# Cross-engine waits of the TensorE stream on the shared PSUM banks, and clamping of wait counts at the pipeline's ends, in a 16-step fused ViT tower kernel

A Trainium2 kernel in raw Bass, reviewed for correctness before it was run.

## The reference

~~~python
import numpy as np
import jax
import jax.numpy as jnp
def _softmax(x, axis=-1):
    return jax.nn.softmax(x, axis=axis)
def _gelu(x):
    return jax.nn.gelu(x, approximate=True)
def _silu(x):
    return jax.nn.silu(x)
def _sigmoid(x):
    return jax.nn.sigmoid(x)
def _layernorm(x, axis=-1, eps=1e-05):
    m = jnp.mean(x, axis=axis, keepdims=True)
    v = jnp.var(x, axis=axis, keepdims=True)
    return (x - m) / jnp.sqrt(v + eps)
def _scatter_add(tgt, idx, src, axis=0):
    return tgt.at[idx].add(src)
def _segment_sum(src, seg, n):
    return jax.ops.segment_sum(src, seg, n)
kernel_name = 'mk_vit_tower_d1_tok_img1024_r4_361add'
def setup_inputs(seed: int=0):
    np.random.seed(seed)
    _w = jnp.asarray
    def _rec_inputs():
        import jax
        import jax.numpy as jnp
        _rk = jax.random.key(seed)
        x = -7.10856e-05 + 0.999911 * jax.random.normal(jax.random.fold_in(_rk, 1), (16, 1, 1024, 256), jnp.float32)
        return x
    x = _rec_inputs()
    def _L0_tok_setup():
        import jax, jax.numpy as jnp
        import numpy as np
        B, T, X, D, H = (16, 1, 1024, 256, 128)
        key = jax.random.key(seed)
        k0, k1, k2 = jax.random.split(key, 3)
        s1 = 1.0 / np.sqrt(D)
        s2 = 1.0 / np.sqrt(H)
        return {'encoder_outputs': jax.random.normal(k0, (B, T, X, D), dtype=jnp.float32), 'W1': jax.random.uniform(k1, (D, H), minval=-s1, maxval=s1, dtype=jnp.float32), 'b1': jnp.zeros((H,), dtype=jnp.float32), 'W2': jax.random.uniform(k2, (H, 1), minval=-s2, maxval=s2, dtype=jnp.float32), 'b2': jnp.zeros((1,), dtype=jnp.float32)}
    _L0_tok_all = _L0_tok_setup()
    _L0_tok_in = {k: v for k, v in _L0_tok_all.items() if k in ('W1', 'b1', 'W2', 'b2')}
    del _L0_tok_all
    def _L0_attn_setup():
        import jax, jax.numpy as jnp
        import numpy as np
        T, B, D = (512, 8, 256)
        N_STATE, BLK = (256, 8)
        NB = N_STATE // BLK
        def _reference_tuple_inner(x, W_k, W_v, W_q):
            Tn, Bn, Dn = x.shape
            xf = x.reshape(Tn * Bn, Dn)
            k = (xf @ W_k.T).reshape(Tn, Bn, NB, BLK)
            v = (xf @ W_v.T).reshape(Tn, Bn, NB, BLK)
            q = (xf @ W_q.T).reshape(Tn, Bn, NB, BLK)
            S0 = jnp.zeros((Bn, NB, BLK, BLK), dtype=x.dtype)
            def step(S, kvq):
                k_t, v_t, q_t = kvq
                k_norm = k_t / (jnp.linalg.norm(k_t, axis=-1, keepdims=True) + 1e-06)
                retrieved = jnp.einsum('bnij,bnj->bni', S, k_norm)
                delta = v_t - retrieved
                S_new = jnp.tanh(S + jnp.einsum('bni,bnj->bnij', delta, k_norm))
                Sq = jnp.einsum('bnij,bnj->bni', S_new, q_t).reshape(Bn, NB * BLK)
                out = Sq * jax.nn.silu(Sq)
                return (S_new, out)
            S_final, outputs = jax.lax.scan(step, S0, (k, v, q))
            return (outputs, S_final)
        key = jax.random.key(seed)
        k1, k2, k3, k4 = jax.random.split(key, 4)
        scale = float(np.sqrt(2.0 / (N_STATE + D)))
        return {'x': jax.random.normal(k1, (T, B, D), dtype=jnp.float32), 'W_k': jax.random.normal(k2, (N_STATE, D), dtype=jnp.float32) * scale, 'W_v': jax.random.normal(k3, (N_STATE, D), dtype=jnp.float32) * scale, 'W_q': jax.random.normal(k4, (N_STATE, D), dtype=jnp.float32) * scale}
    _L0_attn_all = _L0_attn_setup()
    _L0_attn_in = {k: v for k, v in _L0_attn_all.items() if k in ('W_k', 'W_v', 'W_q')}
    del _L0_attn_all
    def _L0_ffn_setup():
        import jax, jax.numpy as jnp
        import numpy as np
        NUM_GEMMS = 8
        HIDDEN = 256
        INTER = 1024
        key = jax.random.key(seed)
        k_x, k_w1, k_b1, k_w2, k_b2 = jax.random.split(key, 5)
        x = jax.random.normal(k_x, (8, 512, HIDDEN), dtype=jnp.float32)
        s1 = 1.0 / np.sqrt(HIDDEN)
        s2 = 1.0 / np.sqrt(INTER)
        W1 = jax.random.uniform(k_w1, (NUM_GEMMS, INTER, HIDDEN), jnp.float32, -s1, s1)
        b1 = jax.random.uniform(k_b1, (NUM_GEMMS, INTER), jnp.float32, -s1, s1)
        W2 = jax.random.uniform(k_w2, (NUM_GEMMS, HIDDEN, INTER), jnp.float32, -s2, s2)
        b2 = jax.random.uniform(k_b2, (NUM_GEMMS, HIDDEN), jnp.float32, -s2, s2)
        return {'x': x, 'W1': W1, 'b1': b1, 'W2': W2, 'b2': b2}
    _L0_ffn_all = _L0_ffn_setup()
    _L0_ffn_in = {k: v for k, v in _L0_ffn_all.items() if k in ('W1', 'b1', 'W2', 'b2')}
    del _L0_ffn_all
    return {'x': x, 'L0_tok_W1': _L0_tok_in['W1'], 'L0_tok_b1': _L0_tok_in['b1'], 'L0_tok_W2': _L0_tok_in['W2'], 'L0_tok_b2': _L0_tok_in['b2'], 'L0_attn_W_k': _L0_attn_in['W_k'], 'L0_attn_W_v': _L0_attn_in['W_v'], 'L0_attn_W_q': _L0_attn_in['W_q'], 'L0_ffn_W1': _L0_ffn_in['W1'], 'L0_ffn_b1': _L0_ffn_in['b1'], 'L0_ffn_W2': _L0_ffn_in['W2'], 'L0_ffn_b2': _L0_ffn_in['b2']}
def reference(x, L0_tok_W1, L0_tok_b1, L0_tok_W2, L0_tok_b2, L0_attn_W_k, L0_attn_W_v, L0_attn_W_q, L0_ffn_W1, L0_ffn_b1, L0_ffn_W2, L0_ffn_b2):
    import jax
    import jax.numpy as jnp
    def _L0_tok_ref(encoder_outputs, W1, b1, W2, b2):
        import jax, jax.numpy as jnp
        import numpy as np
        B, T, X, D, H = (16, 1, 1024, 256, 128)
        h = jnp.tanh(encoder_outputs @ W1 + b1)
        energy = h @ W2 + b2
        energy = jnp.transpose(energy, (0, 3, 2, 1))
        weights = jax.nn.softmax(jnp.squeeze(energy, -1), axis=1)
        out = (encoder_outputs * weights[..., None]).sum(axis=1)
        return out
    def _L0_attn_ref(x, W_k, W_v, W_q):
        import jax, jax.numpy as jnp
        import numpy as np
        T, B, D = (512, 8, 256)
        N_STATE, BLK = (256, 8)
        NB = N_STATE // BLK
        def _reference_tuple_inner(x, W_k, W_v, W_q):
            Tn, Bn, Dn = x.shape
            xf = x.reshape(Tn * Bn, Dn)
            k = (xf @ W_k.T).reshape(Tn, Bn, NB, BLK)
            v = (xf @ W_v.T).reshape(Tn, Bn, NB, BLK)
            q = (xf @ W_q.T).reshape(Tn, Bn, NB, BLK)
            S0 = jnp.zeros((Bn, NB, BLK, BLK), dtype=x.dtype)
            def step(S, kvq):
                k_t, v_t, q_t = kvq
                k_norm = k_t / (jnp.linalg.norm(k_t, axis=-1, keepdims=True) + 1e-06)
                retrieved = jnp.einsum('bnij,bnj->bni', S, k_norm)
                delta = v_t - retrieved
                S_new = jnp.tanh(S + jnp.einsum('bni,bnj->bnij', delta, k_norm))
                Sq = jnp.einsum('bnij,bnj->bni', S_new, q_t).reshape(Bn, NB * BLK)
                out = Sq * jax.nn.silu(Sq)
                return (S_new, out)
            S_final, outputs = jax.lax.scan(step, S0, (k, v, q))
            return (outputs, S_final)
        return _reference_tuple_inner(x, W_k, W_v, W_q)[0]
    def _L0_ffn_ref(x, W1, b1, W2, b2):
        import jax, jax.numpy as jnp
        import numpy as np
        NUM_GEMMS = 8
        HIDDEN = 256
        INTER = 1024
        orig_shape = x.shape
        token_num = int(np.prod(orig_shape[:-1]))
        m = token_num // NUM_GEMMS
        xg = x.reshape(NUM_GEMMS, m, HIDDEN)
        h1 = jnp.einsum('gmh,goh->gmo', xg, W1) + b1[:, None, :]
        h2 = jnp.einsum('gmo,gho->gmh', h1, W2) + b2[:, None, :]
        return h2.reshape(orig_shape)
    h = _L0_tok_ref(x, L0_tok_W1, L0_tok_b1, L0_tok_W2, L0_tok_b2)
    h = h + _L0_attn_ref(_layernorm(h, axis=-1), L0_attn_W_k, L0_attn_W_v, L0_attn_W_q)
    h = h + _L0_ffn_ref(_layernorm(h, axis=-1), L0_ffn_W1, L0_ffn_b1, L0_ffn_W2, L0_ffn_b2)
    return h
_drawn_inputs = setup_inputs
def setup_inputs(seed=0):
    import zlib
    import numpy as np
    out = dict(_drawn_inputs(seed))
    spreads = {'L0_tok_b1': (0.0, 0.1)}
    factors = {'L0_ffn_b1': 5.905, 'L0_ffn_b2': 6.78}
    for name, (base, spread) in spreads.items():
        noise = np.random.default_rng([zlib.crc32(name.encode()), seed]).standard_normal(out[name].shape)
        drawn = base * np.exp(spread * noise) if base else spread * noise
        out[name] = jnp.asarray(drawn.astype(out[name].dtype))
    for name, factor in factors.items():
        out[name] = (out[name] * factor).astype(out[name].dtype)
    return out
~~~

## The kernel before

This version failed with a data race:

~~~text
PsumBankConflict: PSUM bank conflict (core 0): Activation READ(frt_b) and the earlier PE WRITE(frt_b) both use PSUM bank 7, partitions 0-31, and nothing orders them: the earlier instruction is PE instruction #8 and engine Activation is only synchronized with PE instructions through #2. Two engines may not access one 2048-byte PSUM bank within the same 32-partition quadrant at the same time, reads included and whether or not their bytes overlap (here partitions 0-127 on PE and 0-127 on Activation): the bank is one single-ported RAM per partition and the hardware does not arbitrate. On trn2 the NEFF runs to completion and NRT reports TRAINIUM_NC_ERROR_TYPE_PSUM_COLLISION (NRT_EXEC_COMPLETED_WITH_ERR, code 1004), a colliding read can return corrupted data and a colliding Activation or DVE write is mostly dropped; measured for every pairing of a PE write, an Activation read or write and a DVE read or write in one block, clean across quadrants and across banks. Order the two with a semaphore wait, or put them on different banks. (neuron-cc's scheduler fences such pairs, in a pass concourse does not run; Tile serializes the accesses to each PSUM bank.)
Prior Instruction I-1850 :  PE Matmult out=[dt.float32@frt_b_set:[[512, 128], [1, 128]]] in=[dt.float32@xt_in_set+896:[[2048, 128], [1, 128]], dt.float32@tw1_set+128:[[256, 128], [1, 128]]] start_tensor_calc=False stop_tensor_calc=True tile_size=(128, 128) tile_position=(0, 0)  update:S[tok_ready]++1
[cut]
~~~

~~~python
import concourse.bass as bass
from concourse import mybir
from contextlib import ExitStack
STEPS, BATCH, DIM = 16, 1024, 256
HIDDEN = 128
BLOCKS, BLK = 32, 8
GROUPS, INTER = 8, 1024
LN_EPS, NORM_EPS = 1e-5, 1e-6
P = 128
KT = DIM // P
SLOTS = STEPS * BATCH // P
LANES = BATCH // P
PER_GROUP = SLOTS // GROUPS
QUAD = 4
PLANE = BLOCKS * BLK
STATE = BLK * PLANE
HALF = STATE // 2
OT = INTER // P
L_TOK = 18
L_XW = 12
L_KEY = 7
L_RET = 2
L_DEL = 1
L_UPD = 0
L_QRY = -1
L_OUT = -2
L_FFN = -7
FIRST_TURN, LAST_TURN = -L_TOK - QUAD, SLOTS - 1 - L_FFN
LOOP_FROM = 10
LOOP_TURNS = 16
LOOP_COUNT = (SLOTS - L_TOK - QUAD - LOOP_FROM) // LOOP_TURNS
LOOP_TO = LOOP_FROM + LOOP_COUNT * LOOP_TURNS
def vit_tower_kernel(nc, x_rows, x_cols, tok_w1, tok_b1, tok_w2, tok_b2, w_k, w_q, w_v,
                     ffn_w1, ffn_b1, ffn_w2, ffn_b2, out):
    f32 = mybir.dt.float32
    i32 = mybir.dt.int32
    ALU = mybir.AluOpType
    ACT = mybir.ActivationFunctionType
    AX = mybir.AxisListType
    ctx = ExitStack()
    with ctx:
        def sb(name, shape, dt=f32):
            return ctx.enter_context(nc.sbuf_tensor(name, shape, dt))
        def pb(name, shape):
            return ctx.enter_context(nc.psum_tensor(name, shape, f32))
        def sem(name):
            return ctx.enter_context(nc.semaphore(name))
        state = sb("state", [P, LANES, STATE])
        ret_prod = sb("ret_prod", [P, STATE])
        out_prod = sb("out_prod", [P, STATE])
        xt_in = sb("xt_in", [P, 2, QUAD, KT, P])
        x_in = sb("x_in", [P, 2, QUAD, DIM])
        xw = sb("xw", [P, 16, DIM])
        xn = sb("xn", [P, 2, DIM])
        xnT = sb("xnT", [P, 16, KT, P])
        key = sb("key", [P, 8, DIM])
        key_sq = sb("key_sq", [P, 2, DIM])
        nkey = sb("nkey", [P, 4, DIM])
        deltaT = sb("deltaT", [P, 2, KT, P])
        silu = sb("silu", [P, 2, DIM])
        outT = sb("outT", [P, 2, KT, P])
        h2 = sb("h2", [P, 8, DIM])
        xn2 = sb("xn2", [P, 2, DIM])
        xn2T = sb("xn2T", [P, 2, KT, P])
        y = sb("y", [P, 4, DIM])
        th = sb("th", [P, QUAD, P])
        w1g = sb("w1g", [P, OT, DIM])
        w2g = sb("w2g", [P, OT, DIM])
        b1g = sb("b1g", [P, OT])
        b2g = sb("b2g", [P, KT])
        wc = sb("wc", [P, KT, DIM])
        bc = sb("bc", [P, KT, P])
        wk_s = sb("wk_s", [P, KT, DIM])
        wq_s = sb("wq_s", [P, KT, DIM])
        wv_s = sb("wv_s", [P, KT, DIM])
        tw1 = sb("tw1", [P, KT, HIDDEN])
        tb1 = sb("tb1", [P, 1])
        tw2 = sb("tw2", [P, 1])
        tb2 = sb("tb2", [P, 1])
        ident = sb("ident", [P, P])
        eul = sb("eul", [P, QUAD])
        mone = sb("mone", [P, QUAD])
        mhalf = sb("mhalf", [P, QUAD])
        energy = sb("energy", [P, QUAD])
        sm = sb("sm", [P, 3, QUAD])
        weight = sb("weight", [P, 2, QUAD])
        raw1 = sb("raw1", [P, 2, 6])
        raw2 = sb("raw2", [P, 2, 6])
        stat1 = sb("stat1", [P, 2, QUAD, 2])
        stat2 = sb("stat2", [P, 2, QUAD, 2])
        ve1 = sb("ve1", [P, QUAD])
        ve2 = sb("ve2", [P, QUAD])
        mr1 = sb("mr1", [P, QUAD])
        mr2 = sb("mr2", [P, QUAD])
        rstd1 = sb("rstd1", [P, 2, QUAD])
        rstd2 = sb("rstd2", [P, 2, QUAD])
        shift1 = sb("shift1", [P, 2, QUAD])
        shift2 = sb("shift2", [P, 2, QUAD])
        QB = QUAD * BLOCKS
        sumsq = sb("sumsq", [P, 2, QB])
        seed_i = sb("seed_i", [P, QB], i32)
        root = sb("root", [P, 3, QB])
        nt = sb("nt", [P, 6, QB])
        nnorm = sb("nnorm", [P, QB])
        nrecip = sb("nrecip", [P, 2, QB])
        warm = sb("warm", [P, 1])
        upd = pb("upd", [P, STATE])
        del_b = pb("del_b", [P, 512])
        qry_b = pb("qry_b", [P, 512])
        rec_b = pb("rec_b", [P, 512])
        frt_b = pb("frt_b", [P, 512])
        setup_in = sem("setup_in")
        ident_ok = sem("ident_ok")
        state_zero = sem("state_zero")
        warm_ok = sem("warm_ok")
        xt_loaded = [sem("xt_loaded0"), sem("xt_loaded1")]
        x_loaded = [sem("x_loaded0"), sem("x_loaded1")]
        group_in = sem("group_in")
        stored = [sem(f"stored{i}") for i in range(4)]
        tok_ready = sem("tok_ready")
        th_ready = sem("th_ready")
        en_ready = sem("en_ready")
        e_ready = sem("e_ready")
        sm_step = sem("sm_step")
        xw_ready = sem("xw_ready")
        raw1_ok = sem("raw1_ok")
        stat1_ok = sem("stat1_ok")
        ln1_step = sem("ln1_step")
        xn_ready = sem("xn_ready")
        tr_ready = sem("tr_ready")
        xnT_ready = sem("xnT_ready")
        xn2T_ready = sem("xn2T_ready")
        key_b_ready = sem("key_b_ready")
        key_ready = sem("key_ready")
        ksq_ready = sem("ksq_ready")
        sumsq_ok = sem("sumsq_ok")
        seed_sh = sem("seed_sh")
        seed_ok = sem("seed_ok")
        newt = sem("newt")
        NEWT = 12
        nrec_ok = sem("nrec_ok")
        nkey_ok = sem("nkey_ok")
        ret_done = sem("ret_done")
        dT_ready = sem("dT_ready")
        dT_out = sem("dT_out")
        del_ready = sem("del_ready")
        outer_done = sem("outer_done")
        sum_done = sem("sum_done")
        state_new = sem("state_new")
        qry_ready = sem("qry_ready")
        outp_done = sem("outp_done")
        sqT_ready = sem("sqT_ready")
        silu_ready = sem("silu_ready")
        outT_ready = sem("outT_ready")
        ik_ready = sem("ik_ready")
        h2_ready = sem("h2_ready")
        raw2_ok = sem("raw2_ok")
        stat2_ok = sem("stat2_ok")
        ln2_step = sem("ln2_step")
        xn2_ready = sem("xn2_ready")
        y_ready = sem("y_ready")
        wc_b_ready = sem("wc_b_ready")
        wc_ready = sem("wc_ready")
        bc_b_ready = sem("bc_b_ready")
        bc_ready = sem("bc_ready")
        gp_past = sem("gp_past")
        dve_past = sem("dve_past")
        block = ctx.enter_context(nc.Block())
        SETUP_DMAS = 8
        class Turn:
            def __init__(self, it, n):
                self.it, self.n, self.static = it, n, isinstance(it, int)
            def has(self, lead):
                return not self.static or 0 <= self.n + lead < SLOTS
            def slot(self, lead):
                return self.n + lead
            def wait(self, eng, s, lead, per=1, part=None):
                c = per * (self.n + lead) + (per if part is None else part)
                self._wait(eng, s, per * 16, c)
            def quad(self, lead):
                n = self.n + lead
                return n // QUAD if n % QUAD == 0 and self.has(lead) else None
            def wait_quad(self, eng, s, q, per, part):
                c = per * q + part
                self._wait(eng, s, per * 4, c)
            def _wait(self, eng, s, per_turn, c):
                assert self.static or c >= 0
                if c > 0 or not self.static:
                    eng.wait_ge(s, per_turn * self.it + c)
        def run(eng, turn):
            for n in range(FIRST_TURN, LOOP_FROM):
                turn(Turn(0, n))
            with eng.Fori(0, LOOP_COUNT) as it:
                for n in range(LOOP_FROM, LOOP_FROM + LOOP_TURNS):
                    turn(Turn(it, n))
            for n in range(LOOP_TO, LAST_TURN + 1):
                turn(Turn(0, n))
        def planes(ap):
            return ap.rearrange("p (j n i) -> p j n i", n=BLOCKS, i=BLK)
        @block.sync
        def _(sp):
            sp.dma_start(tw1[:], tok_w1).then_inc(setup_in, 16)
            sp.dma_start(tb1[:], tok_b1).then_inc(setup_in, 16)
            sp.dma_start(tw2[:], tok_w2).then_inc(setup_in, 16)
            sp.dma_start(tb2[:], tok_b2.broadcast_to([P, 1])).then_inc(setup_in, 16)
            def load_group(g):
                sp.dma_start(w1g[:], ffn_w1[g]).then_inc(group_in, 16)
                sp.dma_start(w2g[:], ffn_w2[g]).then_inc(group_in, 16)
                sp.dma_start(b1g[:], ffn_b1[g]).then_inc(group_in, 16)
                sp.dma_start(b2g[:], ffn_b2[g]).then_inc(group_in, 16)
            def turn(t):
                q = t.quad(L_TOK + QUAD)
                if q is not None:
                    t.wait(sp, tok_ready, L_TOK - 1)
                    sp.dma_start(xt_in[:, q % 2], x_cols[4 * t.it + q]).then_inc(xt_loaded[q % 2], 16)
                if t.n == FIRST_TURN:
                    sp.dma_start(wk_s[:], w_k).then_inc(setup_in, 16)
                    sp.dma_start(wq_s[:], w_q).then_inc(setup_in, 16)
                    sp.dma_start(wv_s[:], w_v).then_inc(setup_in, 16)
                    load_group(0)
                q = t.quad(L_XW + QUAD)
                if q is not None:
                    t.wait(sp, xw_ready, L_XW - 1)
                    sp.dma_start(x_in[:, q % 2], x_rows[4 * t.it + q]).then_inc(x_loaded[q % 2], 16)
                if (t.n - 8) % 16 == 0 and t.has(L_FFN + PER_GROUP - 1):
                    g = (t.n - 8) // 16 + 1
                    if not t.static or 1 <= g < GROUPS:
                        sp.wait_ge(bc_ready, 2 * t.it + 2 * g)
                        load_group(t.it + g)
                if t.has(L_FFN):
                    s = t.slot(L_FFN)
                    t.wait(sp, y_ready, L_FFN)
                    sp.dma_start(out[16 * t.it + s], y[:, s % 4]).then_inc(stored[s % 4], 16)
            run(sp, turn)
            for i in range(4):
                sp.wait_ge(stored[i], 16 * SLOTS // 4)
        @block.gpsimd
        def _(gp):
            nc.gpsimd.memset(ident[:], 0.0).then_inc(ident_ok, 1)
            gp.wait_ge(ident_ok, 1)
            nc.gpsimd.affine_select(out=ident[:], in_=ident[:], compare_op=ALU.not_equal, fill=1.0, base=0,
                                    pattern=[[-1, P]], channel_multiplier=1).then_inc(ident_ok, 1)
            nc.gpsimd.memset(eul[:], 2.718281828459045).then_inc(ident_ok, 1)
            nc.gpsimd.memset(mone[:], -1.0).then_inc(ident_ok, 1)
            nc.gpsimd.memset(mhalf[:], -0.5).then_inc(ident_ok, 1)
            for b in range(LANES):
                nc.gpsimd.memset(state[:, b], 0.0).then_inc(state_zero, 1)
            gp.wait_ge(ident_ok, 5)
            gp.wait_ge(state_zero, LANES)
            def rstd(t, q, stat, ve, mr, r, sh, steps, stat_ok, used, lead):
                t.wait(gp, stat_ok, lead + QUAD - 1)
                t.wait(gp, used, lead - QUAD - 1)
                b = q % 2
                gp.sem_inc(gp_past, 1)
                nc.gpsimd.tensor_scalar(ve[:], stat[:, b, :, 1], 1.0, LN_EPS, ALU.mult, ALU.add).then_inc(steps, 1)
                t.wait_quad(gp, steps, q, 4, 1)
                nc.gpsimd.tensor_tensor(r[:, b], ve[:], mhalf[:], ALU.pow).then_inc(steps, 1)
                t.wait_quad(gp, steps, q, 4, 2)
                nc.gpsimd.tensor_tensor(mr[:], stat[:, b, :, 0], r[:, b], ALU.mult).then_inc(steps, 1)
                t.wait_quad(gp, steps, q, 4, 3)
                gp.sem_inc(gp_past, 1)
                nc.gpsimd.tensor_scalar(sh[:, b], mr[:], -1.0, 0.0, ALU.mult, ALU.add).then_inc(steps, 1)
            def softmax(t, q):
                t.wait_quad(gp, e_ready, q, 1, 1)
                t.wait(gp, xw_ready, L_XW + 1 - QUAD - 1)
                b = q % 2
                nc.gpsimd.tensor_tensor(sm[:, 0], energy[:], energy[:], ALU.subtract).then_inc(sm_step, 1)
                t.wait_quad(gp, sm_step, q, 4, 1)
                nc.gpsimd.tensor_tensor(sm[:, 1], eul[:], sm[:, 0], ALU.pow).then_inc(sm_step, 1)
                t.wait_quad(gp, sm_step, q, 4, 2)
                nc.gpsimd.tensor_tensor(sm[:, 2], sm[:, 1], mone[:], ALU.pow).then_inc(sm_step, 1)
                t.wait_quad(gp, sm_step, q, 4, 3)
                nc.gpsimd.tensor_tensor(weight[:, b], sm[:, 1], sm[:, 2], ALU.mult).then_inc(sm_step, 1)
            def key_norm(t, q):
                b = q % 2
                s = sumsq[:, b]
                k = [0]
                tt, ts = nc.gpsimd.tensor_tensor, nc.gpsimd.tensor_scalar
                def step(op, dst, *args):
                    if op is ts:
                        gp.sem_inc(gp_past, 1)
                    op(dst, *args).then_inc(newt, 1)
                    k[0] += 1
                    if k[0] < NEWT:
                        t.wait_quad(gp, newt, q, NEWT, k[0])
                t.wait_quad(gp, seed_ok, q, 1, 1)
                step(tt, nt[:, 0], root[:, 0], root[:, 0], ALU.mult)
                step(tt, nt[:, 1], nt[:, 0], s, ALU.mult)
                step(ts, nt[:, 2], nt[:, 1], 0.375, -1.25, ALU.mult, ALU.add)
                step(tt, nt[:, 3], nt[:, 2], nt[:, 1], ALU.mult)
                step(ts, nt[:, 2], nt[:, 3], 1.0, 1.875, ALU.mult, ALU.add)
                step(tt, root[:, 1], root[:, 0], nt[:, 2], ALU.mult)
                step(tt, nt[:, 0], root[:, 1], root[:, 1], ALU.mult)
                step(tt, nt[:, 1], nt[:, 0], s, ALU.mult)
                step(ts, nt[:, 2], nt[:, 1], -0.5, 1.5, ALU.mult, ALU.add)
                step(tt, root[:, 2], root[:, 1], nt[:, 2], ALU.mult)
                step(tt, nt[:, 4], root[:, 2], s, ALU.mult)
                t.wait_quad(gp, nrec_ok, q - 1, 1, 1)
                step(ts, nnorm[:], nt[:, 4], -1.0, -NORM_EPS, ALU.mult, ALU.add)
                assert k[0] == NEWT
            def turn(t):
                q = t.quad(L_KEY - 4)
                if q is not None:
                    key_norm(t, q)
                q = t.quad(L_XW + 1)
                if q is not None:
                    softmax(t, q)
                q = t.quad(L_KEY + 1)
                if q is not None:
                    rstd(t, q, stat1, ve1, mr1, rstd1, shift1, ln1_step, stat1_ok, xn_ready, L_KEY + 1)
                q = t.quad(L_FFN + 1)
                if q is not None:
                    rstd(t, q, stat2, ve2, mr2, rstd2, shift2, ln2_step, stat2_ok, xn2_ready, L_FFN + 1)
                if t.has(L_RET):
                    m = t.slot(L_RET)
                    q = m // QUAD
                    t.wait_quad(gp, nrec_ok, q, 1, 1)
                    t.wait(gp, key_ready, L_RET)
                    t.wait(gp, outer_done, L_RET - 4, per=2)
                    nc.gpsimd.tensor_tensor(
                        nkey[:, m % 4].rearrange("p (j n) -> p j n", n=BLOCKS),
                        key[:, m % 8].rearrange("p (j n) -> p j n", n=BLOCKS),
                        nrecip[:, q % 2, (m % QUAD) * BLOCKS:(m % QUAD + 1) * BLOCKS].unsqueeze(1)
                        .broadcast_to([P, BLK, BLOCKS]), ALU.mult).then_inc(nkey_ok, 1)
                    t.wait(gp, nkey_ok, L_RET)
                    t.wait(gp, dT_ready, L_RET - 1)
                    for half in range(2):
                        t.wait(gp, state_new, L_RET - LANES, per=2, part=half + 1)
                        lo = half * HALF
                        nk = nkey[:, m % 4, half * P:(half + 1) * P]
                        nc.gpsimd.tensor_tensor(
                            ret_prod[:, lo:lo + HALF].rearrange("p (c i) -> p c i", i=BLK),
                            state[:, m % LANES, lo:lo + HALF].rearrange("p (c i) -> p c i", i=BLK),
                            nk.unsqueeze(2).broadcast_to([P, P, BLK]), ALU.mult).then_inc(ret_done, 1)
            run(gp, turn)
        @block.tensor
        def _(pe):
            mm = nc.tensor.matmul
            def tr(dst, src, start=False, stop=False):
                return mm(dst, src, ident[:], start=start, stop=stop, is_transpose=True, skip_group_check=True)
            def plane_sums(prod, dst, done, t, lead, start):
                for j in range(BLK):
                    if j % (BLK // 2) == 0:
                        t.wait(pe, done, lead, per=2, part=j // (BLK // 2) + 1)
                    for h in range(KT):
                        col = j * PLANE + h * P
                        last = tr(dst[:, h * P:(h + 1) * P], prod[:, col:col + P],
                                  start=start and j == 0 and h == 0, stop=(j == BLK - 1))
                return last
            def turn(t):
                new_group = t.slot(L_FFN) % PER_GROUP == 0 and t.has(L_FFN)
                g = t.slot(L_FFN) // PER_GROUP
                if new_group:
                    pe.wait_ge(group_in, 64 * t.it + 64 * (g + 1))
                    t.wait(pe, ksq_ready, L_KEY - 1)
                    for k in range(KT):
                        for o in range(OT):
                            last = mm(frt_b[:, k * DIM:(k + 1) * DIM], w1g[:, o, k * P:(k + 1) * P], w2g[:, o, :],
                                      start=(k == 0 and o == 0), stop=(o == OT - 1), skip_group_check=True)
                    last.then_inc(wc_b_ready, 1)
                if t.has(L_QRY):
                    s = t.slot(L_QRY)
                    t.wait(pe, outp_done, L_QRY - 1, per=2)
                    for k in range(KT):
                        last = mm(qry_b[:, 0:DIM], xnT[:, s % 16, k, :], wq_s[:, k, :], start=(k == 0),
                                  stop=(k == KT - 1))
                    last.then_inc(qry_ready, 1)
                if t.has(L_DEL):
                    s = t.slot(L_DEL)
                    t.wait(pe, h2_ready, L_OUT - 1)
                    t.wait(pe, y_ready, L_FFN - 1)
                    for h in range(KT):
                        for k in range(KT):
                            mm(rec_b[:, h * P:(h + 1) * P], wv_s[:, k, h * P:(h + 1) * P], xnT[:, s % 16, k, :],
                               start=(h == 0 and k == 0), stop=False, skip_group_check=True)
                    plane_sums(ret_prod, rec_b, ret_done, t, L_DEL, start=False).then_inc(dT_ready, 1)
                if new_group:
                    pe.wait_ge(wc_ready, t.it + g + 1)
                    for h in range(KT):
                        for o in range(OT):
                            last = mm(frt_b[:, h:h + 1], w2g[:, o, h * P:(h + 1) * P], b1g[:, o:o + 1],
                                      start=(h == 0 and o == 0), stop=(o == OT - 1), skip_group_check=True)
                    last.then_inc(bc_b_ready, 1)
                q = t.n + L_TOK - QUAD
                quad_over = q % QUAD == 0 and t.has(L_TOK - QUAD)
                if quad_over or t.has(L_TOK):
                    if t.n == -L_TOK:
                        pe.wait_ge(setup_in, 16 * 7)
                        pe.wait_ge(ident_ok, 2)
                    t.wait(pe, ksq_ready, L_KEY - 1)
                    if new_group:
                        pe.wait_ge(bc_ready, 2 * t.it + 2 * (g + 1))
                opened = False
                if quad_over:
                    t.wait(pe, th_ready, L_TOK - 1)
                    for i in range(QUAD):
                        last = mm(frt_b[:, P + i:P + i + 1], th[:, i, :], tw2[:], start=(i == 0), stop=True,
                                  skip_group_check=True)
                        opened = True
                    last.then_inc(en_ready, 1)
                if t.has(L_TOK):
                    s = t.slot(L_TOK)
                    if s % QUAD == 0:
                        pe.wait_ge(xt_loaded[s // QUAD % 2], 32 * t.it + 16 * (s // QUAD // 2 + 1))
                    for k in range(KT):
                        last = mm(frt_b[:, 0:P], tw1[:, k, :], xt_in[:, s // QUAD % 2, s % QUAD, k, :],
                                  start=(k == 0 and not opened), stop=(k == KT - 1), skip_group_check=True)
                    last.then_inc(tok_ready, 1)
                if t.has(L_OUT):
                    t.wait(pe, dT_out, L_DEL)
                    plane_sums(out_prod, rec_b, outp_done, t, L_OUT, start=True).then_inc(sqT_ready, 1)
                if t.has(L_DEL):
                    s = t.slot(L_DEL)
                    t.wait(pe, dT_out, L_DEL)
                    t.wait(pe, outer_done, L_DEL - 1, per=2)
                    for h in range(KT):
                        last = tr(del_b[:, h * P:(h + 1) * P], deltaT[:, s % 2, h, :], start=(h == 0), stop=True)
                    last.then_inc(del_ready, 1)
                if t.has(L_KEY) or t.has(L_FFN):
                    t.wait(pe, th_ready, L_TOK) if t.has(L_TOK) else None
                    if quad_over:
                        pe.wait_ge(e_ready, 4 * t.it + q // QUAD + 1)
                    if t.has(L_KEY):
                        s = t.slot(L_KEY)
                        t.wait(pe, xn_ready, L_KEY)
                        for k in range(KT):
                            last = tr(frt_b[:, k * P:(k + 1) * P], xn[:, s % 2, k * P:(k + 1) * P],
                                      start=(k == 0), stop=True)
                    if t.has(L_FFN):
                        s = t.slot(L_FFN)
                        t.wait(pe, xn2_ready, L_FFN)
                        for k in range(KT):
                            last = tr(frt_b[:, DIM + k * P:DIM + (k + 1) * P], xn2[:, s % 2, k * P:(k + 1) * P],
                                      start=(k == 0 and not t.has(L_KEY)), stop=True)
                    last.then_inc(tr_ready, 1)
                if t.has(L_KEY):
                    s = t.slot(L_KEY)
                    t.wait(pe, xnT_ready, L_KEY)
                    if t.has(L_FFN):
                        t.wait(pe, xn2T_ready, L_FFN)
                    for k in range(KT):
                        last = mm(frt_b[:, 0:DIM], xnT[:, s % 16, k, :], wk_s[:, k, :], start=(k == 0),
                                  stop=(k == KT - 1))
                    last.then_inc(key_b_ready, 1)
                if t.has(L_OUT) or t.has(L_FFN):
                    if t.has(L_OUT):
                        s = t.slot(L_OUT)
                        t.wait(pe, outT_ready, L_OUT)
                        for h in range(KT):
                            last = tr(rec_b[:, h * P:(h + 1) * P], outT[:, s % 2, h, :], start=(h == 0), stop=True)
                    if t.has(L_FFN):
                        s = t.slot(L_FFN)
                        if not t.has(L_OUT):
                            t.wait(pe, y_ready, L_FFN - 1)
                            t.wait(pe, h2_ready, L_OUT - 1) if t.has(L_OUT - 1) else None
                        t.wait(pe, xn2T_ready, L_FFN)
                        if new_group:
                            pe.wait_ge(bc_ready, 2 * t.it + 2 * (g + 1))
                        for k in range(KT):
                            mm(rec_b[:, DIM:2 * DIM], xn2T[:, s % 2, k, :], wc[:, k, :],
                               start=(k == 0 and not t.has(L_OUT)), stop=False, skip_group_check=True)
                        for h in range(KT):
                            last = tr(rec_b[:, DIM + h * P:DIM + (h + 1) * P], bc[:, h, :], stop=True)
                    last.then_inc(ik_ready, 1)
            run(pe, turn)
        @block.scalar
        def _(act):
            fn = nc.scalar.activation
            act.wait_ge(ident_ok, 2)
            fn(warm[:], ident[:, 0:1], ACT.Silu).then_inc(warm_ok, 1)
            def turn(t):
                if t.has(L_XW):
                    s = t.slot(L_XW)
                    qp = s // QUAD % 2
                    if s % QUAD == 0:
                        act.wait_ge(x_loaded[qp], 32 * t.it + 16 * (s // QUAD // 2 + 1))
                        t.wait_quad(act, sm_step, s // QUAD, 4, 4)
                    t.wait(act, h2_ready, L_XW - 16)
                    t.wait(act, stat1_ok, L_XW - 16)
                    fn(xw[:, s % 16], x_in[:, qp, s % QUAD], ACT.Copy,
                       scale=weight[:, qp, s % QUAD:s % QUAD + 1]).then_inc(xw_ready, 1)
                if t.has(L_KEY):
                    s = t.slot(L_KEY)
                    qp = s // QUAD % 2
                    t.wait_quad(act, ln1_step, s // QUAD, 4, 4)
                    fn(xn[:, s % 2], xw[:, s % 16], ACT.Identity, scale=rstd1[:, qp, s % QUAD:s % QUAD + 1],
                       bias=shift1[:, qp, s % QUAD:s % QUAD + 1]).then_inc(xn_ready, 1)
                if t.has(L_FFN):
                    s = t.slot(L_FFN)
                    qp = s // QUAD % 2
                    t.wait_quad(act, ln2_step, s // QUAD, 4, 4)
                    fn(xn2[:, s % 2], h2[:, s % 8], ACT.Identity, scale=rstd2[:, qp, s % QUAD:s % QUAD + 1],
                       bias=shift2[:, qp, s % QUAD:s % QUAD + 1]).then_inc(xn2_ready, 1)
                new_group = t.slot(L_FFN) % PER_GROUP == 0 and t.has(L_FFN)
                g = t.slot(L_FFN) // PER_GROUP
                if new_group:
                    act.wait_ge(wc_b_ready, t.it + g + 1)
                    fn(wc[:].rearrange("p k d -> p (k d)"), frt_b[:], ACT.Copy).then_inc(wc_ready, 1)
                if t.has(L_DEL):
                    s = t.slot(L_DEL)
                    t.wait(act, dT_ready, L_DEL)
                    t.wait(act, del_ready, L_DEL - 2)
                    fn(deltaT[:, s % 2].rearrange("p h b -> p (h b)"), rec_b[:, 0:DIM], ACT.Copy).then_inc(dT_out, 1)
                if new_group:
                    act.wait_ge(bc_b_ready, t.it + g + 1)
                    for h in range(KT):
                        fn(bc[:, h, :], frt_b[:, h:h + 1].broadcast_to([P, P]), ACT.Identity,
                           bias=b2g[:, h:h + 1]).then_inc(bc_ready, 1)
                q = t.n + L_TOK - QUAD
                if q % QUAD == 0 and t.has(L_TOK - QUAD):
                    if t.n + L_TOK == QUAD:
                        act.wait_ge(setup_in, 16 * 7)
                    act.wait_ge(en_ready, 4 * t.it + q // QUAD + 1)
                    t.wait_quad(act, sm_step, q // QUAD - 1, 4, 4)
                    if t.has(L_TOK):
                        t.wait(act, tok_ready, L_TOK)
                    fn(energy[:], frt_b[:, P:P + QUAD], ACT.Identity, bias=tb2[:]).then_inc(e_ready, 1)
                if t.has(L_TOK):
                    s = t.slot(L_TOK)
                    if t.n + L_TOK == 0:
                        act.wait_ge(setup_in, 16 * 7)
                    t.wait(act, tok_ready, L_TOK)
                    fn(th[:, s % QUAD], frt_b[:, 0:P], ACT.Tanh, bias=tb1[:]).then_inc(th_ready, 1)
                if t.has(L_OUT):
                    s = t.slot(L_OUT)
                    t.wait(act, sqT_ready, L_OUT)
                    fn(silu[:, s % 2], rec_b[:, 0:DIM], ACT.Silu).then_inc(silu_ready, 1)
                if t.has(L_KEY) or t.has(L_FFN):
                    act.wait_ge(tr_ready, 16 * t.it + t.n + L_KEY + 1)
                    if t.has(L_KEY):
                        s = t.slot(L_KEY)
                        t.wait(act, qry_ready, L_KEY - 16)
                        fn(xnT[:, s % 16].rearrange("p k b -> p (k b)"), frt_b[:, 0:DIM],
                           ACT.Copy).then_inc(xnT_ready, 1)
                    if t.has(L_FFN):
                        s = t.slot(L_FFN)
                        fn(xn2T[:, s % 2].rearrange("p k b -> p (k b)"), frt_b[:, DIM:2 * DIM],
                           ACT.Copy).then_inc(xn2T_ready, 1)
                for half in range(2):
                    if t.has(L_UPD):
                        s = t.slot(L_UPD)
                        lo = half * HALF
                        t.wait(act, sum_done, L_UPD, per=2, part=half + 1)
                        if half == 0:
                            t.wait(act, sqT_ready, L_UPD - LANES)
                        fn(state[:, s % LANES, lo:lo + HALF], upd[:, lo:lo + HALF], ACT.Tanh).then_inc(state_new, 1)
                if t.has(L_KEY):
                    s = t.slot(L_KEY)
                    t.wait(act, key_b_ready, L_KEY)
                    t.wait(act, nkey_ok, L_KEY - 8)
                    fn(key[:, s % 8], frt_b[:, 0:DIM], ACT.Copy).then_inc(key_ready, 1)
                    t.wait(act, sumsq_ok, L_KEY - 2)
                    fn(key_sq[:, s % 2], frt_b[:, 0:DIM], ACT.Square).then_inc(ksq_ready, 1)
            run(act, turn)
        @block.vector
        def _(dve):
            tt = nc.vector.tensor_tensor
            def turn(t):
                q = t.quad(L_KEY - 4)
                if q is not None:
                    b = q % 2
                    t.wait(dve, sumsq_ok, L_KEY - 4 + QUAD - 1)
                    t.wait_quad(dve, newt, q - 1, NEWT, NEWT)
                    nc.vector.tensor_scalar(seed_i[:], sumsq[:, b].bitcast(i32), 1, None,
                                            ALU.logical_shift_right).then_inc(seed_sh, 1)
                    t.wait_quad(dve, seed_sh, q, 1, 1)
                    nc.vector.tensor_scalar(root[:, 0].bitcast(i32), seed_i[:], -1.0, float(0x5f3759df),
                                            ALU.mult, ALU.add).then_inc(seed_ok, 1)
                if t.has(L_UPD):
                    s = t.slot(L_UPD)
                    t.wait(dve, nkey_ok, L_UPD)
                    t.wait(dve, del_ready, L_UPD)
                    nk = nkey[:, s % 4].rearrange("p (j n) -> p j n", n=BLOCKS)
                    delta = del_b[:, 0:DIM].rearrange("p (n i) -> p n i", i=BLK)
                    JH = BLK // 2
                    for half in range(2):
                        t.wait(dve, state_new, L_UPD - 1, per=2, part=half + 1)
                        tt(planes(upd[:, half * HALF:(half + 1) * HALF]),
                           delta.unsqueeze(1).broadcast_to([P, JH, BLOCKS, BLK]),
                           nk[:, half * JH:(half + 1) * JH].unsqueeze(3).broadcast_to([P, JH, BLOCKS, BLK]),
                           ALU.mult).then_inc(outer_done, 1)
                    for half in range(2):
                        lo = half * HALF
                        t.wait(dve, outer_done, L_UPD, per=2, part=half + 1)
                        tt(upd[:, lo:lo + HALF], state[:, s % LANES, lo:lo + HALF], upd[:, lo:lo + HALF],
                           ALU.subtract).then_inc(sum_done, 1)
                if t.has(L_OUT):
                    s = t.slot(L_OUT)
                    t.wait(dve, silu_ready, L_OUT)
                    tt(outT[:, s % 2].rearrange("p h b -> p (h b)"), rec_b[:, 0:DIM], silu[:, s % 2],
                       ALU.mult).then_inc(outT_ready, 1)
                if t.has(L_XW):
                    s = t.slot(L_XW)
                    t.wait(dve, xw_ready, L_XW)
                    nc.vector.bn_stats(raw1[:, s % 2], xw[:, s % 16]).then_inc(raw1_ok, 1)
                if t.has(L_QRY):
                    s = t.slot(L_QRY)
                    t.wait(dve, qry_ready, L_QRY)
                    t.wait(dve, sqT_ready, L_QRY - 1)
                    for half in range(2):
                        lo = half * HALF
                        t.wait(dve, state_new, L_QRY, per=2, part=half + 1)
                        tt(out_prod[:, lo:lo + HALF].rearrange("p (c i) -> p c i", i=BLK),
                           state[:, s % LANES, lo:lo + HALF].rearrange("p (c i) -> p c i", i=BLK),
                           qry_b[:, half * P:(half + 1) * P].unsqueeze(2).broadcast_to([P, P, BLK]),
                           ALU.mult).then_inc(outp_done, 1)
                if t.has(L_XW):
                    s = t.slot(L_XW)
                    t.wait(dve, raw1_ok, L_XW)
                    t.wait_quad(dve, ln1_step, s // QUAD - 2, 4, 4)
                    dve.sem_inc(dve_past, 1)
                    nc.vector.bn_aggr(stat1[:, s // QUAD % 2, s % QUAD], raw1[:, s % 2]).then_inc(stat1_ok, 1)
                if t.has(L_OUT) or t.has(L_FFN):
                    dve.wait_ge(ik_ready, 16 * t.it + t.n + L_OUT + 1)
                if t.has(L_OUT):
                    s = t.slot(L_OUT)
                    t.wait(dve, xn2_ready, L_OUT - 8)
                    tt(h2[:, s % 8], rec_b[:, 0:DIM], xw[:, s % 16], ALU.add).then_inc(h2_ready, 1)
                if t.has(L_FFN):
                    s = t.slot(L_FFN)
                    t.wait_quad(dve, stored[s % 4], s // 4, 16, 0)
                    tt(y[:, s % 4], rec_b[:, DIM:2 * DIM], h2[:, s % 8], ALU.add).then_inc(y_ready, 1)
                if t.has(L_OUT):
                    s = t.slot(L_OUT)
                    t.wait(dve, h2_ready, L_OUT)
                    nc.vector.bn_stats(raw2[:, s % 2], h2[:, s % 8]).then_inc(raw2_ok, 1)
                if t.has(L_KEY):
                    s = t.slot(L_KEY)
                    q = s // QUAD
                    t.wait(dve, ksq_ready, L_KEY)
                    t.wait_quad(dve, newt, q - 2, NEWT, NEWT)
                    nc.vector.tensor_reduce(
                        sumsq[:, q % 2, (s % QUAD) * BLOCKS:(s % QUAD + 1) * BLOCKS],
                        key_sq[:, s % 2].rearrange("p (j n) -> p n j", n=BLOCKS), AX.X,
                        ALU.add).then_inc(sumsq_ok, 1)
                if t.has(L_OUT):
                    s = t.slot(L_OUT)
                    t.wait(dve, raw2_ok, L_OUT)
                    t.wait_quad(dve, ln2_step, s // QUAD - 2, 4, 4)
                    dve.sem_inc(dve_past, 1)
                    nc.vector.bn_aggr(stat2[:, s // QUAD % 2, s % QUAD], raw2[:, s % 2]).then_inc(stat2_ok, 1)
                q = t.quad(L_KEY - 4)
                if q is not None:
                    t.wait_quad(dve, newt, q, NEWT, NEWT)
                    t.wait(dve, nkey_ok, L_KEY - 4 - QUAD - 1)
                    nc.vector.reciprocal(nrecip[:, q % 2], nnorm[:]).then_inc(nrec_ok, 1)
            run(dve, turn)
def kernel(x, L0_tok_W1, L0_tok_b1, L0_tok_W2, L0_tok_b2, L0_attn_W_k, L0_attn_W_v, L0_attn_W_q,
           L0_ffn_W1, L0_ffn_b1, L0_ffn_W2, L0_ffn_b2):
    import numpy as np
    import concourse.bacc as bacc
    from concourse import mybir
    from concourse.bass_utils import run_bass_kernel_spmd
    rows = np.asarray(x).reshape(SLOTS, P, DIM)
    x_rows = rows.reshape(SLOTS // QUAD, QUAD, P, DIM).transpose(0, 2, 1, 3)
    x_cols = rows.reshape(SLOTS // QUAD, QUAD, P, KT, P).transpose(0, 4, 1, 3, 2)
    def jn(w):
        return np.asarray(w).reshape(BLOCKS, BLK, KT, P).transpose(3, 2, 1, 0).reshape(P, KT, DIM)
    arrays = {
        "x_rows": x_rows,
        "x_cols": x_cols,
        "tok_w1": np.asarray(L0_tok_W1).reshape(KT, P, HIDDEN).transpose(1, 0, 2),
        "tok_b1": np.asarray(L0_tok_b1).reshape(P, 1),
        "tok_w2": np.asarray(L0_tok_W2),
        "tok_b2": np.asarray(L0_tok_b2).reshape(1, 1),
        "w_k": jn(L0_attn_W_k),
        "w_q": jn(L0_attn_W_q),
        "w_v": np.asarray(L0_attn_W_v).reshape(DIM, KT, P).transpose(2, 1, 0),
        "ffn_w1": np.asarray(L0_ffn_W1).reshape(GROUPS, P, OT, DIM),
        "ffn_b1": np.asarray(L0_ffn_b1).reshape(GROUPS, P, OT),
        "ffn_w2": np.asarray(L0_ffn_W2).transpose(0, 2, 1).reshape(GROUPS, P, OT, DIM),
        "ffn_b2": np.asarray(L0_ffn_b2).reshape(GROUPS, KT, P).transpose(0, 2, 1),
    }
    arrays = {name: np.ascontiguousarray(a) for name, a in arrays.items()}
    nc = bacc.Bacc("TRN2", target_bir_lowering=False, num_devices=1)
    args = [nc.dram_tensor(name, a.shape, mybir.dt.float32, kind="ExternalInput").ap() for name, a in arrays.items()]
    out = nc.dram_tensor("out", (SLOTS, P, DIM), mybir.dt.float32, kind="ExternalOutput").ap()
    by_name = dict(zip(arrays, args))
    vit_tower_kernel(nc, out=out, **by_name)
    r = run_bass_kernel_spmd(nc, [arrays], core_ids=[0])
    return r.results[0]["out"].reshape(STEPS, BATCH, DIM)
~~~

## The change

The kernel runs 128 slots through a hand-synchronised software pipeline over all engines, with a static prologue, a six-trip loop and a static epilogue. This change makes TensorE wait for every earlier ScalarE or VectorE reader of `frt_b` and `rec_b` before it writes those banks again, including in turns where some pipeline stages are absent. To let the same wait lines serve the epilogue, `Turn.wait` clamps a static count to `per * SLOTS`, so a wait on a stage that has ended asks for its final total.

~~~diff
--- before.py
+++ after.py
@@ -175,8 +175,10 @@
             def slot(self, lead):
                 return self.n + lead
             def wait(self, eng, s, lead, per=1, part=None):
                 c = per * (self.n + lead) + (per if part is None else part)
+                if self.static:
+                    c = min(c, per * SLOTS)
                 self._wait(eng, s, per * 16, c)
             def quad(self, lead):
                 n = self.n + lead
                 return n // QUAD if n % QUAD == 0 and self.has(lead) else None
@@ -351,9 +353,11 @@
                 new_group = t.slot(L_FFN) % PER_GROUP == 0 and t.has(L_FFN)
                 g = t.slot(L_FFN) // PER_GROUP
                 if new_group:
                     pe.wait_ge(group_in, 64 * t.it + 64 * (g + 1))
+                    t.wait(pe, th_ready, L_TOK - 1)
                     t.wait(pe, ksq_ready, L_KEY - 1)
+                    t.wait(pe, xn2T_ready, L_FFN - 1)
                     for k in range(KT):
                         for o in range(OT):
                             last = mm(frt_b[:, k * DIM:(k + 1) * DIM], w1g[:, o, k * P:(k + 1) * P], w2g[:, o, :],
                                       start=(k == 0 and o == 0), stop=(o == OT - 1), skip_group_check=True)
@@ -386,14 +390,15 @@
                 if quad_over or t.has(L_TOK):
                     if t.n == -L_TOK:
                         pe.wait_ge(setup_in, 16 * 7)
                         pe.wait_ge(ident_ok, 2)
+                    t.wait(pe, th_ready, L_TOK - 1)
                     t.wait(pe, ksq_ready, L_KEY - 1)
+                    t.wait(pe, xn2T_ready, L_FFN - 1)
                     if new_group:
                         pe.wait_ge(bc_ready, 2 * t.it + 2 * (g + 1))
                 opened = False
                 if quad_over:
-                    t.wait(pe, th_ready, L_TOK - 1)
                     for i in range(QUAD):
                         last = mm(frt_b[:, P + i:P + i + 1], th[:, i, :], tw2[:], start=(i == 0), stop=True,
                                   skip_group_check=True)
                         opened = True
@@ -407,8 +412,10 @@
                                   start=(k == 0 and not opened), stop=(k == KT - 1), skip_group_check=True)
                     last.then_inc(tok_ready, 1)
                 if t.has(L_OUT):
                     t.wait(pe, dT_out, L_DEL)
+                    t.wait(pe, h2_ready, L_OUT - 1)
+                    t.wait(pe, y_ready, L_FFN - 1)
                     plane_sums(out_prod, rec_b, outp_done, t, L_OUT, start=True).then_inc(sqT_ready, 1)
                 if t.has(L_DEL):
                     s = t.slot(L_DEL)
                     t.wait(pe, dT_out, L_DEL)
@@ -416,9 +423,11 @@
                     for h in range(KT):
                         last = tr(del_b[:, h * P:(h + 1) * P], deltaT[:, s % 2, h, :], start=(h == 0), stop=True)
                     last.then_inc(del_ready, 1)
                 if t.has(L_KEY) or t.has(L_FFN):
-                    t.wait(pe, th_ready, L_TOK) if t.has(L_TOK) else None
+                    t.wait(pe, th_ready, L_TOK)
+                    t.wait(pe, ksq_ready, L_KEY - 1)
+                    t.wait(pe, xn2T_ready, L_FFN - 1)
                     if quad_over:
                         pe.wait_ge(e_ready, 4 * t.it + q // QUAD + 1)
                     if t.has(L_KEY):
                         s = t.slot(L_KEY)
@@ -451,9 +460,9 @@
                     if t.has(L_FFN):
                         s = t.slot(L_FFN)
                         if not t.has(L_OUT):
                             t.wait(pe, y_ready, L_FFN - 1)
-                            t.wait(pe, h2_ready, L_OUT - 1) if t.has(L_OUT - 1) else None
+                            t.wait(pe, h2_ready, L_OUT - 1)
                         t.wait(pe, xn2T_ready, L_FFN)
                         if new_group:
                             pe.wait_ge(bc_ready, 2 * t.it + 2 * (g + 1))
                         for k in range(KT):
~~~

## The check

The check is the build for the chip, then a run in the instruction-level simulator with its race detector on. The run must end, and the outputs must be finite and agree with the reference within bounds. The ways it can end:

A. it passes
B. a data race: two accesses to the same memory (SBUF, PSUM or DRAM) that nothing orders, a PSUM bank conflict among them
C. a semaphore race: a wait that different increments can meet, or an increment or clear that is not ordered with a wait and can change what the wait sees
D. deadlock or hang: instructions wait on each other for ever, whether the build finds the cycle, the simulator stops, or the run times out
E. NaN or inf turns up in an output or on the way
F. wrong values: finite, but they differ from the reference by more than the check allows
G. a read of memory that was never written or still holds another tile's data, or an access out of bounds
H. the build refuses the kernel: no space, an operand or instruction that the hardware rules do not allow, or a check of the builder such as low-precision accumulation
I. the chip stops the program with an error

## The review, before the run

**Clamp in `wait`.** Every semaphore that goes through `wait` is incremented `per` times per slot, so its total is `per * SLOTS`. At n=127 to 129, `t.wait(pe, dT_out, L_DEL)` would ask for 129 to 131 of 128 increments; it now asks for 128. `tr_ready` and `ik_ready` count turns and use their own formulas, n+8 and n-1. Both match the turns that increment them. No hang found.

**Loop arithmetic.** `LOOP_COUNT` is 6, the loop covers n=10..105, and the epilogue runs 106..134. Indices modulo 16, 8, 4 and 2 repeat per trip. `xt_loaded` and `x_loaded` gain 32 per trip, `stored` 64 and `newt` 48, all equal to the waits. `group_in` reaches 64 per group, and each `load_group` follows `bc_ready` of the group before.

**`rec_b`.** PE writes it for DEL, OUT, the outT transposes and FFN.
- DEL waits for `h2_ready` and `y_ready` of turn n-1.
- OUT waits for `dT_out`, and now also for `h2_ready` and `y_ready`, which covers n=127..129 where DEL is absent.
- The outT transposes wait for `outT_ready`, which follows silu.
- FFN alone (n=130..134) waits for `y_ready` and the clamped `h2_ready`.

Safe.

**`del_b`, `qry_b`, `upd`.** `outer_done`, `outp_done`, and `state_new`/`sum_done` per half order them. Each half of `upd` is two whole banks. Safe.

**SBUF rings.** The waits on `nkey`, `key`, `key_sq`, `sumsq`, `nrecip`, `xw`, `xnT`, `rstd*`, `th`, `y`, `xt_in` and `x_in` each name the slot that last used the buffer. Safe.

**Numerics.** The softmax is over one element, so the weight is 1. The negative `nnorm` gives the signs that `ALU.subtract` needs. Folding W1 and W2 is exact algebra, because the FFN has no activation. The `start` flags clear the bank once, and the other columns are then overwritten. Safe.

**`frt_b`.** The Trainium skill's PSUM page requires engines to be kept apart per bank and quadrant, not per address, and the whole tile is one bank. ACT reads it for wc, bc, energy, th, xnT, xn2T, key and key_sq.
- Prologue: `t.wait(pe, th_ready, L_TOK - 1)` now holds back every TOK write, which closes the reported conflict.
- n=110 has energy without TOK, and `e_ready` is waited before the transposes.
- n=111..134: `ksq_ready` and `xn2T_ready` of the previous turn are waited before the transposes.

The doubtful place is a group change. PE writes `frt_b[:, h:h+1]` and signals `bc_b_ready`. ACT then reads it twice with `fn(bc[:, h, :], frt_b[:, h:h+1].broadcast_to([P, P]), ...)`. The PE wait on `bc_ready` that precedes the next `frt_b` write sits inside `if quad_over or t.has(L_TOK):`.

Group changes fall at n=7, at n=23 in each trip, and at n=119. At n=7 TOK is slot 25, and in the loop `has` is always true, so both are covered. At n=119, TOK would be slot 137, so `has` is false, and 133 % 4 is 1, so `quad_over` is false. The block is skipped.

PE's remaining waits before `tr(frt_b[:, k * P:(k + 1) * P], xn...)` for KEY slot 126 are these:
- `dT_out` 121: the deltaT copy, which comes before bc in ACT order.
- `outp_done`, `h2_ready` and `y_ready`: DVE turn 118.
- `outer_done` for slot 119: it depends on `state_new` of slot 118, which is ACT turn 118.
- `th_ready` 128, `ksq_ready` 126 and `xn2T_ready` 112: ACT turn 118 or earlier.
- `xn_ready` 127: the top of ACT turn 119, before the wc copy.

None of these follows the two bc reads. The later `pe.wait_ge(bc_ready, ...)` in the FFN section comes after the transposes. The ACT reads of bank 7 and the PE transposes into the same bank and columns are therefore unordered in the last group. The long OUT sums may separate them in time, but no semaphore does. This place deserves the least trust.

Chances: A 5%, B 88%, C 1%, D 2%, E 1%, F 1%, G 1%, H 1%, I 0%.
Forecast: B

## The result

The version failed with a data race.

~~~text
PsumBankConflict: PSUM bank conflict (core 0): PE WRITE(frt_b) and the earlier Activation READ(frt_b) both use PSUM bank 7, partitions 0-31, and nothing orders them: the earlier instruction is Activation instruction #1519 and engine PE is only synchronized with Activation instructions through #1517. Two engines may not access one 2048-byte PSUM bank within the same 32-partition quadrant at the same time, reads included and whether or not their bytes overlap (here partitions 0-127 on Activation and 0-127 on PE): the bank is one single-ported RAM per partition and the hardware does not arbitrate. On trn2 the NEFF runs to completion and NRT reports TRAINIUM_NC_ERROR_TYPE_PSUM_COLLISION (NRT_EXEC_COMPLETED_WITH_ERR, code 1004), a colliding read can return corrupted data and a colliding Activation or DVE write is mostly dropped; measured for every pairing of a PE write, an Activation read or write and a DVE read or write in one block, clean across quadrants and across banks. Order the two with a semaphore wait, or put them on different banks. (neuron-cc's scheduler fences such pairs, in a pass concourse does not run; Tile serializes the accesses to each PSUM bank.)
Prior Instruction I-7323 : ACT Activation out=[dt.float32@bc_set+128:[[256, 128], [1, 128]]] in=[dt.float32@frt_b_set+1:[[512, 128], [0, 128]], dt.float32@b2g_set+1:[[2, 128], [1, 1]], 1, 0] func=ActivationFunctionType.Identity  update:S[bc_ready]++1
Current Instruction I-5269 :  PE Matmult wait:S[xn_ready]>=127 out=[dt.float32@frt_b_set:[[512, 128], [1, 128]]] in=[dt.float32@ident_set:[[128, 128], [1, 128]], dt.float32@xn_set:[[512, 128], [1, 128]]] start_tensor_calc=True stop_tensor_calc=True is_transpose=True tile_size=(128, 128) tile_position=(0, 0) 
~~~

## The repair

A later version passed the same check. Against the failing version:

~~~diff
--- before.py
+++ after.py
@@ -427,6 +427,8 @@
                     t.wait(pe, th_ready, L_TOK)
                     t.wait(pe, ksq_ready, L_KEY - 1)
                     t.wait(pe, xn2T_ready, L_FFN - 1)
+                    if new_group:
+                        pe.wait_ge(bc_ready, 2 * t.it + 2 * (g + 1))
                     if quad_over:
                         pe.wait_ge(e_ready, 4 * t.it + q // QUAD + 1)
                     if t.has(L_KEY):
~~~

## Why

The fault is a missing wait on PE in one epilogue turn, n=119, between ACT's last reads of the `bc` bias columns and PE's next write to the same bank.

`new_group` holds when `t.slot(L_FFN) % PER_GROUP == 0`, that is when (n-7) is a multiple of 16. This happens at n=7, at n=23 in each of the six loop trips, and at n=119, which gives eight groups. In each such turn PE writes `frt_b[:, h:h+1]` and increments `bc_b_ready`. ACT then reads those two columns with `fn(bc[:, h, :], frt_b[:, h:h+1].broadcast_to([P, P]), ACT.Identity, ...)` and increments `bc_ready` twice.

PE's first wait on these reads, `pe.wait_ge(bc_ready, 2 * t.it + 2 * (g + 1))`, stands under `if quad_over or t.has(L_TOK):`. At n=7, TOK is slot 25. In the loop `has` is always true. At n=119, TOK would be slot 137, beyond the last slot 127. `q` is 119+18-4 = 133, and 133 % 4 is 1, so `quad_over` is false too. The whole block is skipped, wait included.

The next write to `frt_b` in PE's order is the KEY transpose. The message shows it with `wait:S[xn_ready]>=127`. For a static turn that count is n+7+1, so n is 119 and the slot is 126. The prior instruction reads `frt_b_set+1` and writes `bc_set+128`, which is the second of the two `bc` reads.

PE's waits before that transpose reach no further:
- `th_ready` is clamped to 128, reached in ACT turn 109.
- `ksq_ready` at 126 and `xn2T_ready` at 112 are reached in ACT turn 118.
- `xn_ready` at 127 comes at the top of ACT turn 119.
- `dT_out` at 121 is the deltaT copy, which in ACT order stands just before the two `bc` reads.

This fits the tool's numbers: PE is synchronized through #1517, and the second `bc` read is #1519. Counting back in ACT's code, #1518 would be the first `bc` read and #1517 the deltaT copy. The other `bc_ready` wait, in the FFN section, comes after the transposes.

The repair adds `if new_group: pe.wait_ge(bc_ready, ...)` before the transposes. At n=119, g is 7, so the wait asks for 16, the total that eight groups of two increments give. It therefore covers both reads. It cures the fault: PE cannot overwrite columns 0 and 1 until ACT has consumed them. It cannot close a cycle, because PE has already issued `bc_b_ready` and the work behind `dT_ready` earlier in the same turn, and the later version passed. At n=7 and in the loop the new wait repeats one already made. Both added lines belong to the repair; nothing else changed.

The reviewed change did not create this hole. The earlier version has the same condition around the same wait, and its transposes had even fewer waits. Its run stopped at another conflict, with PE instruction #8. The added waits carried the run past that one and on to n=119. The runs do not show which of those added waits were needed one by one.

## On a chip

The Trainium skill's PSUM page says the hardware does not arbitrate when a TensorE write and a ScalarE read meet in one bank and quadrant: the run ends with status 1004 and the read can return wrong data. By the code, a transpose that came first would also replace columns 0 and 1, so `bc` for the last group would be wrong. Whether the two would meet in time is not shown; PE's OUT sums and `del_b` transposes stand between the `bc` matmuls and that transpose.

## The review in hindsight

The review was right in both letter and place. The deciding step was to take each wait on `bc_ready` with the condition around it and evaluate that condition at every group change: "At n=119, TOK would be slot 137, so `has` is false, and 133 % 4 is 1, so `quad_over` is false. The block is skipped."

It then listed the waits PE makes between that block and the KEY transpose of slot 126 and placed each one by its ACT or DVE turn. It found that the furthest of them, `dT_out` 121, comes before the two `bc` reads. The message agrees on each point: the transpose waits on `xn_ready>=127`, the unordered read is the second `bc` copy, and PE's knowledge of ACT ends at #1517, two instructions short.

The review also noted that the FFN section's wait on `bc_ready` comes too late, and that is the wait the repair repeats before the transposes.

## What to carry to other kernels

When one stage's code carries the wait that protects a PSUM bank for a later stage, check every turn in which the first stage is absent, above all in the epilogue. For each rare event, such as a group change, list all its turn numbers and evaluate the condition around the wait at each one. A wait that guards a bank belongs before the first write that can follow, under the condition of the event that made the read. Once one conflict is fixed, keep tracing to the last turn, because a run that stops at its first conflict says nothing about later ones.
